# A change to a kernel

A Trainium2 kernel in raw Bass. Each change is traced through the code before it is run; then its result is given, and at the end why.

## The inputs

From the reference program:

~~~python
kernel_name = 'mk_vit_tower_cls_d1_tok_img1024_r4_1208ae'
~~~

The reference program's inputs, by name, type and shape:

~~~text
x: float32 [8, 64, 256, 4]
cls_tok: float32 [1, 1, 256]
L0_tok_Wq_w: float32 [64, 64]
L0_tok_Wq_b: float32 [64]
L0_tok_Wk_w: float32 [64, 64]
L0_tok_Wk_b: float32 [64]
L0_tok_Wv_w: float32 [64, 64]
L0_tok_Wv_b: float32 [64]
L0_tok_w_bias: float32 [256, 256]
L0_tok_out_w: float32 [256, 256]
L0_tok_out_b: float32 [256]
L0_tok_ln_g: float32 [256]
L0_tok_ln_b: float32 [256]
L0_tok_local_mask: bool [256, 256]
L0_attn_w_qkv: float32 [256, 3072]
L0_attn_reattn_w: float32 [16, 16]
L0_attn_ln_gamma: float32 [16]
L0_attn_ln_beta: float32 [16]
L0_attn_w_out: float32 [1024, 256]
L0_attn_b_out: float32 [256]
L0_ffn_w_gate: float32 [1024, 256]
L0_ffn_w_up: float32 [1024, 256]
L0_ffn_w_down: float32 [256, 1024]
~~~

## The kernel

This version passes the check below. Parts that the changes do not touch are left out, as marked.

~~~python
from contextlib import ExitStack
import concourse.bass as bass
from concourse import mybir
F32 = mybir.dt.float32
BF16 = mybir.dt.bfloat16
U8 = mybir.dt.uint8
U32 = mybir.dt.uint32
ALU = mybir.AluOpType
ACT = mybir.ActivationFunctionType
AX = mybir.AxisListType.X
P = 128
B = 8
T = 256
TT = T // P
M = 256
MC = M // P
# ... lines 17 to 19 left out
HP = H // 2
# ... lines 21 to 31 left out
NO = HP // 2
FI = 1024
# ... lines 34 to 38 left out
QMAX = 127.0
QEPS = 1e-5
# ... lines 41 to 52 left out
        self.sem, self.n = sem, len(steps)
        self.order = {s: i + 1 for i, s in enumerate(steps)}
        assert len(self.order) == self.n
    def at(self, b, step):
        return b * self.n + self.order[step]
    def before(self, b, step):
        return b * self.n + self.order[step] - 1
def is_(b, n):
    return isinstance(b, int) and b == n
def build(nc, t):
    with ExitStack() as ctx:
        def sb(name, shape, dt=F32):
            return ctx.enter_context(nc.sbuf_tensor(name, shape, dt))
        def sem(name):
            return ctx.enter_context(nc.semaphore(name))
        def stage(name, steps):
            return Stage(sem(name), steps)
# ... lines 70 to 92 left out
        w_gate = sb("w_gate", [P, MC, FI], BF16)
        w_up = sb("w_up", [P, MC, FI], BF16)
# ... lines 95 to 100 left out
        xt = sb("xt", [P, MC, T])
        xr = sb("xr", [P, TT, M])
        kv = sb("kv", [P, TT, MC, 2, P])
        th = sb("th", [P, MC, T])
# ... lines 105 to 135 left out
        sqb = sb("sqb", [P, 2, 1024])
# ... lines 137 to 154 left out
        obias = sb("obias", [P, HP])
        ot = sb("ot", [P, HP, T + 1])
        otc = sb("otc", [P, HP, B])
# ... lines 158 to 162 left out
        rs_f = sb("rs_f", [P, TT])
        xf = xn
# ... lines 165 to 172 stand in the diff
        s2 = sb("s2", [P, TT])
        s2u = sb("s2u", [P, TT])
        cd = sb("cd", [P, TT])
# ... lines 176 to 179 left out
        big = [ctx.enter_context(nc.psum_tensor(f"big{i}", [P, 1024], F32)) for i in range(3)]
        small = ctx.enter_context(nc.psum_tensor("small", [P, 1024], F32))
        bank = [big[2][:, 0:512], big[2][:, 512:1024], small[:, 0:512], small[:, 512:1024]]
        projected = [big[2], small]
        def mix_place(n):
            return big[(n + 2) % 3]
# ... lines 186 to 192 stand in the diff
        s_w3 = sem("s_w3")
        s_xt = sem("s_xt")
        s_xr = sem("s_xr")
        s_pg = [sem(f"s_pg{hf}") for hf in range(2)]
        s_sh = [[sem(f"s_sh{slot}{part}") for part in range(2)] for slot in range(2)]
# ... lines 198 to 208 stand in the diff
        setup_dve = stage("setup_dve", [
            "ones", "nh", "er", "ack", "hbq", "cst", "cag", "cve", "wb", "cn", "ct",
# ... lines 211 to 213 left out
        setup_act = stage("setup_act", ["ew", "qc"])
        setup_pe = stage("setup_pe", ["ct", "q", "k", "v", "z", "tot"])
        setup_pool = stage("setup_pool", ["crs"] + [(x, i) for i in range(3) for x in ("r", "w", "c")])
        pairs, grps, mixes = range(HP), range(NGRP), range(NMIX)
        pe_a = stage("pe_a", [("kv", 0), ("kv", 1), "q", "den", "num", "h", "xt"])
        act_a = stage("act_a", [("ek", 0), ("ek", 1), "tanh", "xt"])
        dve_a = stage("dve_a", [("kv", 0), ("kv", 1), "rd", "t", "y", "h1", ("st", 0), ("st", 1), ("ag", 0),
                                ("ag", 1), "ve", ("n", 0), ("n", 1), ("st2", 0), ("st2", 1), ("ag2", 0),
                                ("ag2", 1), "ve2", ("n2", 0), ("n2", 1)])
        pool_a = stage("pool_a", ["res", ("ekv", 0), ("ekv", 1), "rs", "g", "b", "rs2"])
        pool_h = stage("pool_h", ["hold"])
        pool_x = stage("pool_x", ["xnv"])
        pool_r = stage("pool_r", [x for n in mixes for x in [(y, n) for y in ("x", "yy", "w")]
                                  + (["qx", "qyy", "qw", "cyy", "cw"] if n == 4 else [])])
        pe_s = stage("pe_s", [("qk", 0), "class", ("s", 0), ("qk", 1)]
                     + [x for p in pairs[1:] for x in ([("qk", p + 1)] if p < HP - 1 else []) + [("s", p)]] + ["pt"])
        act_s = stage("act_s", [("q", 0)] + [x for p in pairs for x in
# ... lines 231 to 257 left out
        ff = ffn_stages("f", TT)
        fc = ffn_stages("fc", 1)
# ... lines 260 to 294 left out
        def _(sp):
            def load(b):
# ... lines 297 to 300 left out
                if not is_(b, 0):
                    sp.dma_start(xt[:], t["x_t"][b]).then_inc(s_xt, 16)
# ... lines 303 to 322 left out
            def store(b):
                for tt in range(TT):
                    sp.wait_ge(ff["dve"].sem, ff["dve"].at(b, ("o", tt)))
# ... lines 326 to 335 left out
            sp.dma_start(xt[:], t["x_t"][0]).then_inc(s_xt, 16)
# ... lines 337 to 351 left out
            sp.wait_ge(fc["dve"].sem, fc["dve"].at(0, ("o", 0)))
            sp.dma_start(out_d[:, 0, :], h3[0:B, 0, :]).then_inc(s_out, 16)
            sp.wait_ge(s_out, 16 * (B * TT + 1))
# ... lines 355 to 363 stand in the diff
                    last.then_inc(pe_a.sem, 1)
            def mixer_q(b):
                if not is_(b, 0):
                    pe.wait_ge(dve_s.sem, dve_s.at(b - 1, "pckt"))
                for c in range(MC):
                    last = mm(bank[2][:, c * T:(c + 1) * T], w_q_tok[:], xt[:, c, :], start=True, stop=True)
                last.then_inc(pe_a.sem, 1)
            def mixer_sums(b):
                pe.wait_ge(act_a.sem, act_a.at(b, ("ek", 1)))
                pe.wait_ge(dve_a.sem, dve_a.at(b, ("kv", 1)))
                if not is_(b, 0) and not is_(b, 1):
                    pe.wait_ge(act_o.sem, act_o.at(b - 2, ("o", 1, NO - 1)))
# ... lines 376 to 383 left out
            def mixer_out(b):
                pe.wait_ge(dve_a.sem, dve_a.at(b, "y"))
                pe.wait_ge(act_a.sem, act_a.at(b, "tanh"))
# ... lines 387 to 393 left out
            def mixer_turn(b):
                for tt in range(TT):
# ... lines 396 to 398 left out
                    for c in range(MC):
# ... lines 400 to 406 stand in the diff
                    pe.wait_ge(setup_dve.sem, setup_dve.at(0, "mean"))
                def class_scores():
                    if not is_(b, 0):
                        pe.wait_ge(dve_r.sem, dve_r.at(b - 1, ("a", NMIX - 3)))
                    for it in range(TT):
                        for c in range(MC):
                            mm(big[1][:, it * H:(it + 1) * H], xnt[:, c, it * P:(it + 1) * P],
                               u_q[:, c, :], start=(c == 0), stop=(c == MC - 1))
                    for c in range(MC):
                        last = mm(big[1][0:H, 64:64 + T], u_k[:, c, :], xnt[:, c, :],
                                  start=(c == 0), stop=(c == MC - 1))
                    last.then_inc(pe_s.sem, 1)
                def qk(p):
                    if p >= 2:
                        pe.wait_ge(act_s.sem, act_s.at(b, ("q", p - 2)))
                    elif p == 1:
# ... lines 423 to 432 left out
                def dots(p):
                    pe.wait_ge(act_s.sem, act_s.at(b, ("q", p)))
                    if p >= 2:
                        pe.wait_ge(act_s.sem, act_s.at(b, ("e", p - 2)))
                    elif p == 1:
                        pe.wait_ge(dve_s.sem, dve_s.at(b, "sq"))
                    elif not is_(b, 0):
                        pe.wait_ge(dve_r.sem, dve_r.at(b - 1, ("a", NMIX - 1)))
                    for it in range(TT):
                        for j in range(2):
                            last = mm(big[p % 2][:, (j * TT + it) * T:(j * TT + it + 1) * T],
# ... lines 444 to 449 left out
                if first_project:
                    first_project()
                dots(0)
                qk(1)
# ... lines 454 to 459 stand in the diff
                pe.wait_ge(dve_s.sem, dve_s.at(b, "sq"))
# ... lines 461 to 478 left out
            def mix_heads(b, n):
                it, jt, hf = group(n)
# ... lines 481 to 487 stand in the diff
                        pe.wait_ge(dve_a.sem, dve_a.at(b + 1, "y"))
                    else:
                        pe.wait_ge(act_o.sem, act_o.at(b - 1, ("o", 1, NO - 1)))
# ... lines 491 to 494 left out
                for i in range(IB // 2):
                    ib = hf * (IB // 2) + i
                    for half in ((0, 64), (64, P)):
                        j = slice(it * T + jt * P + half[0], it * T + jt * P + half[1])
                        for k_hi in range(2):
                            rows = slice(k_hi * 64, k_hi * 64 + 64)
                            last = mm(mix_place(n)[half[0]:half[1], k_hi * 512 + i * 64:k_hi * 512 + (i + 1) * 64],
                                      pg[rows, ib, j], w_rows[rows, it, ib, :], start=True, stop=True)
                last.then_inc(pe_r.sem, 1)
            def values(b, tt, hf):
                if (tt, hf) == (0, 0):
                    pe.wait_ge(pool_x.sem, pool_x.at(b, "xnv"))
                    if not is_(b, 0):
                        pe.wait_ge(ff["dve"].sem, ff["dve"].at(b - 1, ("o", 0)))
                elif (tt, hf) == (0, 1):
                    if not is_(b, 0):
                        pe.wait_ge(ff["dve"].sem, ff["dve"].at(b - 1, ("o", 1)))
# ... lines 512 to 522 left out
            def attend(b, it, g):
                cols = slice(0, P + 2) if it == 0 else mixed(it)
                n = cols.stop - cols.start
                if g == 0:
                    pe.wait_ge(dve_r.sem, dve_r.at(b, "ca" if it == 0 else ("a", NMIX - 1)))
                    if it == 0:
                        if is_(b, 0):
                            pe.wait_ge(setup_dve.sem, setup_dve.at(0, "one_col"))
                        pe.wait_ge(act_v.sem, act_v.at(b, (1, 1)))
                if it == 1 and g == 1 and not is_(b, B - 1) and not is_(b, B - 2):
                    pe.wait_ge(dve_a.sem, dve_a.at(b + 2, ("kv", 0)))
                if it == 0 and g == 1 and not is_(b, B - 1):
                    pe.wait_ge(act_a.sem, act_a.at(b + 1, "xt"))
                if g >= 2:
                    pe.wait_ge(act_o.sem, act_o.at(b, ("o", it, g - 2)))
                for q in range(2):
                    for j in range(2):
                        h = 4 * g + 2 * q + j
                        for jt in range(TT):
                            last = mm(o_bank(it, g)[j * DH:(j + 1) * DH, q * T:q * T + n],
                                      v[:, jt, h * DH:(h + 1) * DH], an[:, jt, h // 2, cols, h % 2],
                                      start=(jt == 0), stop=(jt == TT - 1))
                last.then_inc(pe_o.sem, 1)
            def project(b, it):
                pe.wait_ge(act_o.sem, act_o.at(b, ("o", it, NO - 1)))
                if it == 1 and not is_(b, B - 1):
                    pe.wait_ge(dve_s.sem, dve_s.at(b + 1, "pckt"))
                    if not is_(b, B - 2):
                        pe.wait_ge(act_a.sem, act_a.at(b + 2, "tanh"))
                dst = bank[2][:, it * M:(it + 1) * M]
                for p in range(HP):
                    mm(dst, ot[:, p, in_ot(it)], w_out[:, p, :], start=(p == 0), stop=False)
# ... lines 555 to 578 stand in the diff
                                          w[:, c, hf * 512:(hf + 1) * 512], start=(c == 0), stop=(c == MC - 1))
                        last.then_inc(st["pe"].sem, 1)
                def turn_h(tt):
                    pe.wait_ge(st["dve"].sem, st["dve"].at(b, ("r2", tt)))
                    if tt and not is_(b, B - 1):
                        pe.wait_ge(act_v.sem, act_v.at(b + 1, (0, 0)))
                    elif tt:
                        pe.wait_ge(st["dve"].sem, st["dve"].at(b, ("o", tt - 1)))
                    elif st is fc:
                        pe.wait_ge(ff["dve"].sem, ff["dve"].at(B - 1, ("o", 1)))
                    for k in range(FK):
                        last = nc.tensor.transpose(bank3_bf[:, k * P:k * P + rows], hq[0:rows, k * P:(k + 1) * P],
                                                   ident_bf[0:rows, 0:rows])
                    last.then_inc(st["pe"].sem, 1)
                def down(tt):
                    pe.wait_ge(st["act"].sem, st["act"].at(b, ("ht", tt)))
                    for k in range(FK):
                        last = mm(bank[3][0:rows, 0:M], hqt[:, k, 0:rows], w_down[:, k, :],
                                  start=(k == 0), stop=(k == FK - 1))
                    last.then_inc(st["pe"].sem, 1)
                return turn_x, gate_up, turn_h, down
# ... lines 600 to 633 left out
            def iteration(b, do_scores, do_mixer):
                mix_heads(b, 3)
                if not is_(b, 0):
                    ffn(b - 1, ff, P, TT)[-1](1)
# ... lines 638 to 645 left out
                if do_scores:
                    mixer_turn(b + 1)
                attend(b, 0, 0)
# ... lines 649 to 667 stand in the diff
                project(b, 1)
                turn_h(0)
                if do_mixer:
                    mixer_out(b + 2)
                down(0)
                turn_x(1)
                gate_up(1)
                if do_scores:
                    begin_mixing(b + 1)
                turn_h(1)
                if not do_scores:
                    down(1)
            pe.wait_ge(s_w1, 16 * len(SETUP_MIXER))
            mixer_kv(0)
# ... lines 682 to 684 left out
            mixer_out(0)
            setup_class_qk()
# ... lines 687 to 695 stand in the diff
            begin_mixing(0)
            iteration(0, True, True)
# ... lines 698 to 705 left out
            turn_x, gate_up, turn_h, down = ffn(0, fc, B, 1)
            turn_x(0)
            gate_up(0)
            turn_h(0)
            down(0)
        @block.scalar
        def _(act):
            A = nc.scalar.activation
            def mixer_tanh(b):
# ... lines 715 to 719 left out
                A(th[:], bank[2][:, :].rearrange("p (c l) -> p c l", c=MC), ACT.Tanh, bias=half_bq[:, 0:1],
                  scale=0.5).then_inc(act_a.sem, 1)
            def mixer_exp(b):
                for st in range(TT):
                    act.wait_ge(dve_a.sem, dve_a.at(b, ("kv", st)))
                    A(kv[:, st, :, 0, :], kv[:, st, :, 0, :], ACT.Exp).then_inc(act_a.sem, 1)
            def mixer_turned(b):
                act.wait_ge(pe_a.sem, pe_a.at(b, "xt"))
                if not is_(b, 0):
                    act.wait_ge(pe_s.sem, pe_s.at(b - 1, ("s", HP - 1)))
                    act.wait_ge(pool_x.sem, pool_x.at(b - 1, "xnv"))
                A(xnt[:], bank[2][:, :].rearrange("p (c l) -> p c l", c=MC), ACT.Copy).then_inc(act_a.sem, 1)
            def scores(b, before_last=None):
                def q(p):
                    act.wait_ge(pe_s.sem, pe_s.at(b, ("qk", p)))
                    A(qk_t[:, p % 2, :, :], projected[p % 2][:, :].rearrange("p (w l) -> p w l", w=2)[:, :, 0:T],
                      ACT.Copy).then_inc(act_s.sem, 1)
                q(0)
                for p in pairs:
                    g = p // 2
                    if p < HP - 1:
                        q(p + 1)
                    elif before_last:
                        before_last()
                    act.wait_ge(dve_s.sem, dve_s.at(b, ("nb", p)))
                    if not (is_(b, 0) and g < 2):
                        act.wait_ge(s_sh[g % 2][p % 2], 16 * 2 * (b * 2 + g // 2))
                    for j in range(2):
                        for it in range(TT):
                            h = 2 * p + j
                            last = A(pst[:, g % 2, h % GH, it * T:(it + 1) * T],
                                     big[p % 2][:, (j * TT + it) * T:(j * TT + it + 1) * T], ACT.Exp,
                                     bias=nb[:, h, it:it + 1], scale=SCALE, accum_out=sums[:, h, it:it + 1])
                    last.then_inc(act_s.sem, 1)
                    act.wait_ge(dve_s.sem, dve_s.at(b, ("d", p)))
                    hs = slice(2 * p, 2 * p + 2)
                    A(eck[:, hs, :], dck[:, hs, :], ACT.Exp).then_inc(act_s.sem, 1)
                act.wait_ge(dve_s.sem, dve_s.at(b, "nq"))
                if not is_(b, 0):
                    act.wait_ge(pe_r.sem, pe_r.at(b - 1, "ca"))
                A(pq[:], sqc[:], ACT.Exp, bias=nq[:, 0:1], scale=SCALE, accum_out=sumq[:, 0:1]).then_inc(act_s.sem, 1)
            def square(b, n):
# ... lines 762 to 764 left out
                if n < 2 and not is_(b, 0):
                    act.wait_ge(ff["dve"].sem, ff["dve"].at(b - 1, ("r2", n)))
                A(sqb[:, n % 2, :], mix_place(n)[:, :], ACT.Square, scale=0.5).then_inc(act_r.sem, 1)
            def root(b, n):
# ... lines 769 to 771 left out
                A(y0[:, n % 2, :], var[:, n % 2, :], ACT.Ln, bias=eps_re[:, 0:1]).then_inc(act_r.sem, 1)
                act.wait_ge(act_r.sem, act_r.at(b, ("ln", n)))
                A(y0[:, n % 2, :], y0[:, n % 2, :], ACT.Exp, scale=-0.5).then_inc(act_r.sem, 1)
            def begin_mixing(b):
# ... lines 776 to 781 left out
                A(s257, bank[2][0:H, 64:64 + T + 1], ACT.Square, scale=0.5).then_inc(act_r.sem, 1)
                square(b, 1)
            def mix(b, do_scores):
                for n in mixes[1:]:
# ... lines 786 to 792 left out
                    elif n == 3:
                        act.wait_ge(pe_r.sem, pe_r.at(b, "cv"))
                        A(cvar, bank[3][0:H, 0:T + 1], ACT.Identity, bias=eps_re[0:H, 0:1]).then_inc(act_r.sem, 1)
                        A(cln, bank[3][0:H, 0:T + 1], ACT.Ln, bias=eps_re[0:H, 0:1]).then_inc(act_r.sem, 1)
                        act.wait_ge(act_r.sem, act_r.at(b, "cln"))
                        A(cln, cln, ACT.Exp, scale=-0.5).then_inc(act_r.sem, 1)
                        act.wait_ge(dve_r.sem, dve_r.at(b, "qv"))
                        A(qln[:], qvar[:], ACT.Ln, bias=eps_re[:, 0:1]).then_inc(act_r.sem, 1)
                        act.wait_ge(act_r.sem, act_r.at(b, "qln"))
                        A(qy0[:], qln[:], ACT.Exp, scale=-0.5).then_inc(act_r.sem, 1)
# ... lines 803 to 810 left out
            def attend(b, it, g):
                act.wait_ge(pe_o.sem, pe_o.at(b, ("o", it, g)))
                if g == 0 and not is_(b, 0):
                    act.wait_ge(pool_o.sem, pool_o.at(b - 1, "oc"))
                    act.wait_ge(pe_o.sem, pe_o.at(b - 1, ("out", it)))
                if it == 0:
                    for q in range(2):
                        p = 2 * g + q
                        last = A(obias[:, p:p + 1], o_bank(it, g)[:, q * T + ONE:q * T + ONE + 1], ACT.Copy,
                                 scale=beta[:, p:p + 1])
                    last.then_inc(act_o.sem, 1)
                    act.wait_ge(act_o.sem, act_o.at(b, ("ob", g)))
                dst = slice(0, P + 1) if it == 0 else in_ot(it)
                n = dst.stop - dst.start
                for q in range(2):
                    p = 2 * g + q
                    last = A(ot[:, p, dst], o_bank(it, g)[:, q * T:q * T + n], ACT.Identity, bias=obias[:, p:p + 1],
                             scale=gamma[:, p:p + 1])
                last.then_inc(act_o.sem, 1)
            def values(b, tt, hf):
                if (tt, hf) == (0, 0) and not is_(b, 0):
                    act.wait_ge(pe_o.sem, pe_o.at(b - 1, ("o", 1, NO - 1)))
                act.wait_ge(pe_v.sem, pe_v.at(b, (tt, hf)))
# ... lines 834 to 846 stand in the diff
                if tt:
                    act.wait_ge(st["pe"].sem, st["pe"].at(b, ("dn", tt - 1)))
                A(hqt[:, :, 0:rows], bank3_bf[:, 0:FK * P].rearrange("p (k l) -> p k l", k=FK)[:, :, 0:rows],
                  ACT.Copy).then_inc(st["act"].sem, 1)
            def iteration(b, do_scores, do_mixer):
                mix(b, do_scores)
                if do_scores:
# ... lines 854 to 870 stand in the diff
            for dst, src in SETUP_ACT:
# ... lines 872 to 875 left out
            A(ew_t[:], ew_t[:], ACT.Exp).then_inc(setup_act.sem, 1)
# ... lines 877 to 879 left out
            A(v[:, 0, :], big[0][:, :], ACT.Copy).then_inc(setup_act.sem, 1)
            mixer_turned(0)
            scores(0)
# ... lines 883 to 887 left out
                iteration(b, True, True)
# ... lines 889 to 895 stand in the diff
            V = nc.vector
            def norm_stats(b, st, src, rows, tiles, stats, mv, ve, names):
                s, a, e = names
                c, r = slice(tiles[0], tiles[-1] + 1), slice(0, rows)
                for tt in tiles:
                    V.bn_stats(stats[r, tt, :], src[r, tt, :]).then_inc(st.sem, 1)
                dve.wait_ge(st.sem, st.at(b, (s, tiles[-1])))
                V.memset(ve[r, c], 0.0)
                for tt in tiles:
                    V.bn_aggr(mv[r, tt, :], stats[r, tt, :]).then_inc(st.sem, 1)
                dve.wait_ge(st.sem, st.at(b, (a, tiles[-1])))
                V.tensor_scalar(ve[r, c], mv[r, c, 1], EPS_LN, None, ALU.add).then_inc(st.sem, 1)
            def norm_apply(b, st, src, dst, rows, tiles, mv, rs, pool_st, pool_step):
                dve.wait_ge(pool_st.sem, pool_st.at(b, pool_step))
                r = slice(0, rows)
                for tt in tiles:
                    V.tensor_scalar(dst[r, tt, :], src[r, tt, :], mv[r, tt, 0:1], rs[r, tt:tt + 1],
                                    ALU.subtract, ALU.mult).then_inc(st.sem, 1)
            def mixer_in(b):
                if not is_(b, 0):
                    dve.wait_ge(pe_a.sem, pe_a.at(b - 1, "num"))
                for st in range(TT):
                    dve.wait_ge(pe_a.sem, pe_a.at(b, ("kv", st)))
                    V.tensor_tensor(kv[:, st, :, :, :].rearrange("p c a d -> p c (a d)"),
                                    bank[st][:, :].rearrange("p (c x) -> p c x", c=MC),
                                    b_kv[:, :].unsqueeze(1).to_broadcast([P, MC, 2 * P]), ALU.add)\
                        .then_inc(dve_a.sem, 1)
            def mixer_y(b):
# ... lines 924 to 929 left out
                dve.wait_ge(act_a.sem, act_a.at(b, "tanh"))
# ... lines 931 to 936 left out
            def mixer_out(b):
# ... lines 938 to 941 left out
                V.tensor_tensor(h2[:].rearrange("p t m -> p (t m)"), bank[2][:, :],
                                xr[:].rearrange("p t m -> p (t m)"), ALU.add).then_inc(dve_a.sem, 1)
                dve.wait_ge(dve_a.sem, dve_a.at(b, "h1"))
                norm_stats(b, dve_a, h2, P, range(TT), st_a, mv_a, ve_a, ("st", "ag", "ve"))
            def mixer_first_norm(b):
                norm_apply(b, dve_a, h2, h2, P, range(TT), mv_a, rs_a, pool_a, "rs")
            def mixer_stats(b):
                dve.wait_ge(pool_a.sem, pool_a.at(b, "b"))
# ... lines 950 to 956 stand in the diff
                    .then_inc(dve_s.sem, 1)
                V.tensor_copy(sqc[:, 0:T], big[1][0:H, 64:64 + T]).then_inc(dve_s.sem, 1)
# ... lines 959 to 962 left out
                if first:
                    first()
                def total(p):
                    hs = slice(2 * p, 2 * p + 2)
                    dve.wait_ge(act_s.sem, act_s.at(b, ("eck", p)))
                    V.tensor_tensor(pst[:, p // 2 % 2, 2 * (p % 2):2 * (p % 2) + 2, SUM:SUM + TT],
                                    sums[:, hs, :], eck[:, hs, :], ALU.add).then_inc(dve_s.sem, 1)
# ... lines 970 to 978 left out
                for p in pairs:
                    hs = slice(2 * p, 2 * p + 2)
                    dve.wait_ge(pe_s.sem, pe_s.at(b, ("s", p)))
                    V.reduce_max(mx[:, hs, :], big[p % 2][:, :].rearrange("p (h t l) -> p h t l", h=2, t=TT), AX)\
# ... lines 983 to 985 left out
                                           op0=ALU.mult, op1=ALU.min).then_inc(dve_s.sem, 1)
# ... lines 987 to 992 stand in the diff
                        finish_group(p // 2 - 1)
                    if p in between:
                        between[p]()
                total(HP - 1)
                finish_group(NGRP - 1)
                dve.wait_ge(act_s.sem, act_s.at(b, "eq"))
# ... lines 999 to 1013 left out
            def mix(b, do_scores):
# ... lines 1015 to 1027 left out
                for n in mixes:
# ... lines 1029 to 1037 left out
                    V.scalar_tensor_tensor(out=rstd[:, n % 2, :], in0=nww[:, n % 2, :], scalar=-3.0, in1=y0[:, n % 2, :],
                                           op0=ALU.add, op1=ALU.mult).then_inc(dve_r.sem, 1)
# ... lines 1040 to 1060 left out
            def project(b, it):
                dve.wait_ge(pe_o.sem, pe_o.at(b, ("out", it)))
                if it == 0:
                    dve.wait_ge(pool_h.sem, pool_h.at(b, "hold"))
                    if not is_(b, 0):
                        dve.wait_ge(s_out, 16 * TT * b)
                V.tensor_tensor(h3[:, it, :], bank[2][:, it * M:(it + 1) * M], hold[:, it, :], ALU.add)\
                    .then_inc(dve_o.sem, 1)
# ... lines 1069 to 1071 left out
            def ffn_norm(b, st, rows, tt):
                s, r, c = st["dve"], slice(0, rows), slice(tt, tt + 1)
                if st is ff and tt == 0 and not is_(b, B - 1):
                    dve.wait_ge(pe_a.sem, pe_a.at(b + 1, "xt"))
                norm_apply(b, s, h3, xf, rows, [tt], mv_f, rs_f, st["pool"], ("rs", tt))
                dve.wait_ge(s.sem, s.at(b, ("n", tt)))
                V.tensor_reduce(am[r, c], xf[r, tt, :], AX, ALU.max, apply_absolute_value=True).then_inc(s.sem, 1)
                dve.wait_ge(s.sem, s.at(b, ("am", tt)))
                V.tensor_scalar(am[r, c], am[r, c], QEPS, 1.0 / QMAX, ALU.max, ALU.mult).then_inc(s.sem, 1)
                dve.wait_ge(s.sem, s.at(b, ("amc", tt)))
                V.reciprocal(sx[r, c], am[r, c]).then_inc(s.sem, 1)
            def ffn_quant(b, st, rows, tt):
                s, r, c = st["dve"], slice(0, rows), slice(tt, tt + 1)
                dve.wait_ge(s.sem, s.at(b, ("sx", tt)))
                if not is_(b, 0):
                    dve.wait_ge(st["pe"].sem, st["pe"].at(b - 1, ("xt", tt)))
                V.tensor_scalar(xf[r, tt, :], xf[r, tt, :], sx[r, c], ROUND, ALU.mult, ALU.add)\
                    .then_inc(s.sem, 1)
# ... lines 1090 to 1100 stand in the diff
                ffn_quant(b, st, rows, tt)
                if after:
                    after()
            def ffn_h(b, st, rows, tt, between=None, after_hh=None, after_ah=None):
                s, r, c = st["dve"], slice(0, rows), slice(tt, tt + 1)
# ... lines 1106 to 1115 stand in the diff
                    after_hh()
                dve.wait_ge(s.sem, s.at(b, ("hh", tt)))
                V.tensor_reduce(ah[r, c], w, AX, ALU.max, apply_absolute_value=True).then_inc(s.sem, 1)
# ... lines 1119 to 1129 stand in the diff
                V.tensor_scalar(w, w, s2u[r, c], ROUND, ALU.mult, ALU.add).then_inc(s.sem, 1)
                dve.wait_ge(s.sem, s.at(b, ("r1", tt)))
                if tt:
                    dve.wait_ge(st["pe"].sem, st["pe"].at(b, ("ht", tt - 1)))
                V.tensor_scalar(hq[r, :], w, ROUND, None, ALU.subtract).then_inc(s.sem, 1)
            def ffn_out(b, st, rows, tt):
                s, r = st["dve"], slice(0, rows)
                dve.wait_ge(st["pe"].sem, st["pe"].at(b, ("dn", tt)))
                V.scalar_tensor_tensor(out=h3[r, tt, :], in0=bank[3][r, 0:M], scalar=cd[r, tt:tt + 1],
                                       in1=h3[r, tt, :], op0=ALU.mult, op1=ALU.add).then_inc(s.sem, 1)
            def iteration(b, do_scores, do_mixer):
                mix(b, do_scores)
                h3_0 = dve_o.sem, dve_o.at(b, ("h3", 0))
                if do_scores:
# ... lines 1144 to 1157 stand in the diff
                ffn_stats(b, ff, P, 1, (dve_o.sem, dve_o.at(b, ("h3", 1))))
                if do_scores:
                    row_scales(b + 1, 0)
                ffn_norm(b, ff, P, 1)
                ffn_quant(b, ff, P, 1)
                ffn_out(b, ff, P, 0)
                if do_scores:
                    row_scales(b + 1, 1)
                if do_mixer:
                    mixer_out(b + 2)
                ffn_h(b, ff, P, 1, None, (lambda: mixer_first_norm(b + 2)) if do_mixer else None,
                      (lambda: variance(b + 1, 0)) if do_scores else None)
                if not do_scores:
                    ffn_out(b, ff, P, 1)
# ... lines 1172 to 1238 left out
            then(V.tensor_tensor(v_gamma, bank[3][:, 0:HP], gamma[:], ALU.mult))
            then(V.tensor_tensor(vbt[:, :, H], bank[3][:, 0:HP], beta[:], ALU.mult))
            done("vg")
            then(V.tensor_tensor(vbt[:, :, 0:H], sel, v_gamma.unsqueeze(2).to_broadcast([P, HP, H]), ALU.mult))
            dve.wait_ge(s_w3, 16 * len(SETUP_FFN))
            for i in range(3):
                then(V.tensor_reduce(w_mean[:, i:i + 1], raw[i], mybir.AxisListType.XY, ALU.add,
# ... lines 1246 to 1248 left out
            then(V.tensor_scalar(w_mean[:], bank[3][:, M:M + 3], 1.0 / (FI * M), None, ALU.mult))
            done("mean")
# ... lines 1251 to 1258 stand in the diff
            mixer_out(1)
            mixer_first_norm(1)
# ... lines 1261 to 1268 left out
            V.tensor_tensor(h3[0:B, 0, :], bank[2][0:B, 0:M], cls_row[0:B, :], ALU.add).then_inc(dve_c.sem, 1)
            ffn_x(0, fc, B, 0, (dve_c.sem, dve_c.at(0, "h3")))
            ffn_h(0, fc, B, 0)
            ffn_out(0, fc, B, 0)
        @block.gpsimd
        def _(pool):
# ... lines 1275 to 1280 left out
            def power(b, st, src, ve, rs, rows, c, step):
                pool.wait_ge(src.sem, src.at(b, step))
                G.tensor_tensor(rs[0:rows, c], ve[0:rows, c], neg_half[0:rows, c], ALU.pow).then_inc(st.sem, 1)
            def residual(b):
# ... lines 1285 to 1287 left out
                G.tensor_tensor(xr[:], xr[:], tok_out_b[:].unsqueeze(1).to_broadcast([P, TT, M]), ALU.add)\
                    .then_inc(pool_a.sem, 1)
            def mixer_values(b):
                for st in range(TT):
                    pool.wait_ge(act_a.sem, act_a.at(b, ("ek", st)))
                    G.tensor_tensor(kv[:, st, :, 1, :], kv[:, st, :, 1, :], kv[:, st, :, 0, :], ALU.mult)\
# ... lines 1294 to 1300 stand in the diff
                pool.wait_ge(pool_a.sem, pool_a.at(b, "g"))
                G.tensor_tensor(h2[:], h2[:], tok_b[:].unsqueeze(1).to_broadcast([P, TT, M]), ALU.add)\
                    .then_inc(pool_a.sem, 1)
            def mixer_norm(b):
                power(b, pool_a, dve_a, ve_a, rs_a, P, slice(0, TT), "ve2")
            def copy_xn(b):
                pool.wait_ge(act_a.sem, act_a.at(b, "xt"))
# ... lines 1308 to 1312 left out
            def newton(b, n):
                x, w, y = nwx[:, n % 2, :], nww[:, n % 2, :], y0[:, n % 2, :]
                pool.wait_ge(dve_r.sem, dve_r.at(b, ("v", n)))
                G.tensor_tensor(x, var[:, n % 2, :], eps_re[:, 0:1].to_broadcast([P, 64]), ALU.add)\
# ... lines 1317 to 1321 left out
            def newton_class(b):
                pool.wait_ge(dve_r.sem, dve_r.at(b, "qv"))
                G.tensor_tensor(qx[:], qvar[:], eps_re[:, 0:1].to_broadcast([P, TT]), ALU.add).then_inc(pool_r.sem, 1)
# ... lines 1325 to 1351 left out
            def class_columns(b):
                pool.wait_ge(act_o.sem, act_o.at(b, ("o", 0, NO - 1)))
# ... lines 1354 to 1356 left out
                G.tensor_copy(ackc[:, bass.ds(b, 1)], ack[:, T:T + 1]).then_inc(pool_o.sem, 1)
# ... lines 1358 to 1366 stand in the diff
                if do_scores:
                    copy_xn(b + 1)
                class_columns(b)
                power(b, ff["pool"], ff["dve"], ve_f, rs_f, P, slice(0, 1), ("ve", 0))
                if do_scores:
                    class_probability(b + 1)
                if do_mixer:
                    residual(b + 2)
                    mixer_values(b + 2)
                if do_scores:
                    keep(b + 1)
                power(b, ff["pool"], ff["dve"], ve_f, rs_f, P, slice(1, 2), ("ve", 1))
                if do_scores:
                    scale_weights(b + 1)
                if do_mixer:
                    mixer_out(b + 2)
            pool.wait_ge(setup_dve.sem, setup_dve.at(0, "cve"))
            G.tensor_tensor(rs_f[:, 0:1], ve_f[:, 0:1], neg_half[:, 0:1], ALU.pow).then_inc(setup_pool.sem, 1)
# ... lines 1385 to 1391 stand in the diff
            for i, w in enumerate((w_gate, w_up, w_down)):
                G.tensor_scalar(raw[i], raw[i], w_scale[:, i:i + 1], ROUND, ALU.mult, ALU.add)\
                    .then_inc(setup_pool.sem, 1)
                pool.wait_ge(setup_pool.sem, setup_pool.at(0, ("r", i)))
                G.tensor_scalar(raw[i], raw[i], -ROUND, 1.0, ALU.add, ALU.mult).then_inc(setup_pool.sem, 1)
# ... lines 1397 to 1462 left out
~~~

## The check

Each version is built for the chip and then run in the instruction-level simulator with its race detector on. The run must end, and the outputs must be finite and agree with the reference within bounds. A version can fail by a data race, a semaphore race, a deadlock, NaN or inf, wrong values, a read of memory that it has not written, or a refusal by the build. The simulator fills memory that was never written with NaN and refuses most reads of bytes that still belong to an earlier tile.

## Change 1, to the kernel above

~~~diff
--- before.py
+++ after.py
@@ -165,8 +165,6 @@
         am = sb("am", [P, TT])
         sx = sb("sx", [P, TT])
         cg = sb("cg", [P, TT])
-        cg_half = sb("cg_half", [P, TT])
-        cgu = sb("cgu", [P, TT])
         ah = sb("ah", [P, TT])
         hm = sb("hm", [P, TT])
         cu = sb("cu", [P, TT])
@@ -186,7 +184,10 @@
         def o_bank(it, g):
             return bank[(3, 2)[g % 2] if it == 0 else (3, 0)[g % 2]]
         bank3_bf = bank[3].bitcast(BF16)
+        bank2_bf = bank[2].bitcast(BF16)
         big0_bf = big[0][:, :].bitcast(BF16)
+        def turned_x(ahead):
+            return bank2_bf[:, T * 2:T * 2 + MC * P] if ahead else big0_bf[:, 0:MC * P]
         s_w1 = sem("s_w1")
         s_w = sem("s_w")
         s_w2 = sem("s_w2")
@@ -198,11 +199,11 @@
         s_out = sem("s_out")
         def ffn_stages(tag, tiles):
             each = range(tiles)
-            x_part = ["st", "ag", "ve", "n", "am", "amc", "sx", "q1", "q2", "cg", "cgh", "cu", "cgu"]
-            h_part = ["t", "hh", "ah", "th", "s2", "s2u", "cd", "r1", "r2"]
+            x_part = ["st", "ag", "ve", "n", "am", "amc", "sx", "q1", "q2", "cg", "cu"]
+            h_part = ["hh", "ah", "th", "s2", "s2u", "cd", "r1", "r2"]
             return dict(
                 pe=stage(f"pe_{tag}", [(x, tt) for tt in each for x in ("xt", "g", "gu", "ht", "dn")]),
-                act=stage(f"act_{tag}", [(x, tt) for tt in each for x in ("xt", "tanh", "ht")]),
+                act=stage(f"act_{tag}", [(x, tt) for tt in each for x in ("xt", "silu", "ht")]),
                 dve=stage(f"dve_{tag}", [(x, 0) for x in x_part + h_part] + [(x, tt) for tt in each[1:] for x in x_part]
                           + [("o", 0)] + [(x, tt) for tt in each[1:] for x in h_part + ["o"]]),
                 pool=stage(f"pool_{tag}", [("rs", tt) for tt in each]))
@@ -355,9 +356,9 @@
         @block.tensor
         def _(pe):
             mm = nc.tensor.matmul
-            def mixer_kv(b):
+            def mixer_kv(b, tiles=range(TT)):
                 pe.wait_ge(s_xt, 16 * (b + 1))
-                for st in range(TT):
+                for st in tiles:
                     for c in range(MC):
                         last = mm(bank[st][:, c * T:(c + 1) * T], xt[:, c, st * P:(st + 1) * P], w_kv_tok[:],
                                   start=True, stop=True)
@@ -400,7 +401,7 @@
                         last = mm(bank[2][:, c * T + tt * P:c * T + (tt + 1) * P],
                                   xn[:, tt, c * P:(c + 1) * P], to_place[:], start=True, stop=True)
                 last.then_inc(pe_a.sem, 1)
-            def scores(b, first_project=None):
+            def scores(b, first_project=None, before_last=None):
                 pe.wait_ge(act_a.sem, act_a.at(b, "xt"))
                 if is_(b, 0):
                     pe.wait_ge(dve_a.sem, dve_a.at(b, "h1"))
@@ -454,6 +455,8 @@
                 for p in pairs[1:]:
                     if p < HP - 1:
                         qk(p + 1)
+                    elif before_last:
+                        before_last()
                     dots(p)
             def turn_class(b):
                 pe.wait_ge(dve_s.sem, dve_s.at(b, ("pck", NGRP - 1)))
@@ -481,7 +484,10 @@
                 if n >= 3:
                     pe.wait_ge(dve_r.sem, dve_r.at(b, ("a", n - 3)))
                 elif n and not is_(b, 0):
-                    pe.wait_ge(ff["dve"].sem, ff["dve"].at(b - 1, (("t", "hh")[n - 1], 1)))
+                    if n == 1:
+                        pe.wait_ge(ff["act"].sem, ff["act"].at(b - 1, ("silu", 1)))
+                    else:
+                        pe.wait_ge(ff["dve"].sem, ff["dve"].at(b - 1, ("hh", 1)))
                 elif n == 0:
                     pe.wait_ge(act_s.sem, act_s.at(b, ("e", HP - 1)))
                     if not is_(b, B - 1):
@@ -555,24 +561,24 @@
                 mm(dst, ack[:, it * P:(it + 1) * P], z_cls[:], start=False, stop=True).then_inc(pe_o.sem, 1)
             def ffn(b, st, rows, tiles):
                 def turn_x(tt):
+                    ahead = st is ff and tt == 0 and not is_(b, B - 1)
                     if tt:
                         pe.wait_ge(st["dve"].sem, st["dve"].at(b, ("hh", tt - 1)))
                     elif st is fc:
                         pe.wait_ge(ff["dve"].sem, ff["dve"].at(B - 1, ("hh", 1)))
-                    elif not is_(b, B - 1):
-                        pe.wait_ge(act_s.sem, act_s.at(b + 1, ("e", HP - 2)))
                     pe.wait_ge(st["dve"].sem, st["dve"].at(b, ("q2", tt)))
                     for c in range(MC):
-                        last = nc.tensor.transpose(big0_bf[:, c * P:c * P + rows],
+                        last = nc.tensor.transpose(turned_x(ahead)[:, c * P:c * P + rows],
                                                    xq[0:rows, tt, c * P:(c + 1) * P], ident_bf[0:rows, 0:rows])
                     last.then_inc(st["pe"].sem, 1)
-                def gate_up(tt):
+                def gate_up(tt, parts=(0, 1)):
                     pe.wait_ge(st["act"].sem, st["act"].at(b, ("xt", tt)))
                     if st is ff and tt == 0 and is_(b, 0):
                         pe.wait_ge(setup_pool.sem, setup_pool.at(0, ("c", 2)))
-                    for k, w in enumerate((w_gate, w_up)):
-                        if k and st is ff and tt == 0 and not is_(b, B - 1):
-                            pe.wait_ge(act_s.sem, act_s.at(b + 1, ("e", HP - 1)))
+                    for k in parts:
+                        w = (w_gate, w_up)[k]
+                        if st is ff and tt == 0 and not is_(b, B - 1):
+                            pe.wait_ge(act_s.sem, act_s.at(b + 1, ("e", HP - 2 + k)))
                         for hf in range(2):
                             for c in range(MC):
                                 last = mm(big[k][0:rows, hf * 512:(hf + 1) * 512], xqt[:, c, tt * P:tt * P + rows],
@@ -649,19 +655,26 @@
                 attend(b, 0, 1)
                 attend(b, 0, 2)
                 attend(b, 0, 3)
+                turn_x, gate_up, turn_h, down = ffn(b, ff, P, TT)
+                def before_last():
+                    turn_x(0)
+                    if do_mixer:
+                        mixer_kv(b + 2, [0])
                 if do_scores:
-                    scores(b + 1, lambda: project(b, 0))
+                    scores(b + 1, lambda: project(b, 0), before_last)
+                    if do_mixer:
+                        mixer_kv(b + 2, [1])
                 else:
                     project(b, 0)
-                turn_x, gate_up, turn_h, down = ffn(b, ff, P, TT)
-                turn_x(0)
-                gate_up(0)
+                    turn_x(0)
+                attend(b, 1, 0)
+                gate_up(0, [0])
+                attend(b, 1, 1)
+                gate_up(0, [1])
                 if do_scores:
                     turn_class(b + 1)
-                if do_mixer:
-                    mixer_kv(b + 2)
-                for g in range(NO):
-                    attend(b, 1, g)
+                attend(b, 1, 2)
+                attend(b, 1, 3)
                 if do_mixer:
                     mixer_q(b + 2)
                     mixer_sums(b + 2)
@@ -687,9 +700,9 @@
             mixer_turn(0)
             setup_class_value()
             setup_totals()
-            scores(0)
+            scores(0, None, lambda: mixer_kv(1, [0]))
+            mixer_kv(1, [1])
             turn_class(0)
-            mixer_kv(1)
             mixer_q(1)
             mixer_sums(1)
             mixer_out(1)
@@ -834,13 +847,16 @@
                 A(v[:, tt, hf * 512:(hf + 1) * 512], bank[3][:, :], ACT.Copy).then_inc(act_v.sem, 1)
             def ffn_x(b, st, rows, tt):
                 act.wait_ge(st["pe"].sem, st["pe"].at(b, ("xt", tt)))
+                ahead = st is ff and tt == 0 and not is_(b, B - 1)
                 A(xqt[:, :, tt * P:tt * P + rows],
-                  big0_bf[:, 0:MC * P].rearrange("p (c l) -> p c l", c=MC)[:, :, 0:rows],
+                  turned_x(ahead).rearrange("p (c l) -> p c l", c=MC)[:, :, 0:rows],
                   ACT.Copy).then_inc(st["act"].sem, 1)
-            def ffn_tanh(b, st, rows, tt):
+            def ffn_silu(b, st, rows, tt):
+                if tt == 0:
+                    nc.scalar.preload_act_table_set("silu_and_others")
                 act.wait_ge(st["pe"].sem, st["pe"].at(b, ("g", tt)))
-                act.wait_ge(st["dve"].sem, st["dve"].at(b, ("cgh", tt)))
-                A(sqb[0:rows, tt, :], big[0][0:rows, :], ACT.Tanh, scale=cg_half[0:rows, tt:tt + 1])\
+                act.wait_ge(st["dve"].sem, st["dve"].at(b, ("cg", tt)))
+                A(sqb[0:rows, tt, :], big[0][0:rows, :], ACT.Silu, scale=cg[0:rows, tt:tt + 1])\
                     .then_inc(st["act"].sem, 1)
             def ffn_h(b, st, rows, tt):
                 act.wait_ge(st["pe"].sem, st["pe"].at(b, ("ht", tt)))
@@ -854,17 +870,16 @@
                     scores(b + 1, lambda: ffn_x(b, ff, P, 0))
                 else:
                     ffn_x(b, ff, P, 0)
-                ffn_tanh(b, ff, P, 0)
-                attend(b, 1, 0)
                 if do_mixer:
                     mixer_exp(b + 2)
-                for g in range(1, NO):
+                ffn_silu(b, ff, P, 0)
+                for g in range(NO):
                     attend(b, 1, g)
                 if do_mixer:
                     mixer_tanh(b + 2)
                 ffn_h(b, ff, P, 0)
                 ffn_x(b, ff, P, 1)
-                ffn_tanh(b, ff, P, 1)
+                ffn_silu(b, ff, P, 1)
                 if do_scores:
                     begin_mixing(b + 1)
                 ffn_h(b, ff, P, 1)
@@ -889,7 +904,7 @@
             iteration(B - 2, True, False)
             iteration(B - 1, False, False)
             ffn_x(0, fc, B, 0)
-            ffn_tanh(0, fc, B, 0)
+            ffn_silu(0, fc, B, 0)
             ffn_h(0, fc, B, 0)
         @block.vector
         def _(dve):
@@ -950,7 +965,7 @@
                 norm_stats(b, dve_a, h2, P, range(TT), st_a, mv_a, ve_a, ("st2", "ag2", "ve2"))
             def mixer_norm(b):
                 norm_apply(b, dve_a, h2, xn, P, range(TT), mv_a, rs_a, pool_a, "rs2")
-            def scores(b, first=None, between={}):
+            def scores(b, first=None, between={}, after_last=None):
                 dve.wait_ge(pe_s.sem, pe_s.at(b, "class"))
                 V.tensor_scalar(nsck[:].rearrange("p h t -> p t h"),
                                 big[1][:, 0:TT * H].rearrange("p (t h) -> p t h", t=TT), -SCALE, None, ALU.mult)\
@@ -987,6 +1002,8 @@
                     dve.wait_ge(dve_s.sem, dve_s.at(b, ("nb", p)))
                     V.tensor_tensor(dck[:, hs, :], nb[:, hs, :], nsck[:, hs, :], ALU.subtract)\
                         .then_inc(dve_s.sem, 1)
+                    if p == HP - 1 and after_last:
+                        after_last()
                     if p:
                         total(p - 1)
                     if p and p % 2 == 0:
@@ -1090,11 +1107,7 @@
                 dve.wait_ge(s.sem, s.at(b, ("q1", tt)))
                 V.tensor_scalar(xq[r, tt, :], xf[r, tt, :], ROUND, None, ALU.subtract).then_inc(s.sem, 1)
                 V.tensor_tensor(cg[r, c], am[r, c], w_mean[r, 0:1], ALU.mult).then_inc(s.sem, 1)
-                dve.wait_ge(s.sem, s.at(b, ("cg", tt)))
-                V.tensor_scalar(cg_half[r, c], cg[r, c], 0.5, None, ALU.mult).then_inc(s.sem, 1)
                 V.tensor_tensor(cu[r, c], am[r, c], w_mean[r, 1:2], ALU.mult).then_inc(s.sem, 1)
-                dve.wait_ge(s.sem, s.at(b, ("cu", tt)))
-                V.tensor_tensor(cgu[r, c], cg_half[r, c], cu[r, c], ALU.mult).then_inc(s.sem, 1)
             def ffn_x(b, st, rows, tt, before, after=None):
                 ffn_stats(b, st, rows, tt, before)
                 ffn_norm(b, st, rows, tt)
@@ -1106,10 +1119,7 @@
                 w = sqb[r, tt, :]
                 if between:
                     between()
-                dve.wait_ge(st["act"].sem, st["act"].at(b, ("tanh", tt)))
-                V.scalar_tensor_tensor(out=w, in0=w, scalar=1.0, in1=big[0][r, :], op0=ALU.add, op1=ALU.mult)\
-                    .then_inc(s.sem, 1)
-                dve.wait_ge(s.sem, s.at(b, ("t", tt)))
+                dve.wait_ge(st["act"].sem, st["act"].at(b, ("silu", tt)))
                 dve.wait_ge(st["pe"].sem, st["pe"].at(b, ("gu", tt)))
                 V.tensor_tensor(w, big[1][r, :], w, ALU.mult).then_inc(s.sem, 1)
                 if after_hh:
@@ -1119,11 +1129,11 @@
                 if after_ah:
                     after_ah()
                 dve.wait_ge(s.sem, s.at(b, ("ah", tt)))
-                V.tensor_scalar(hm[r, c], ah[r, c], cgu[r, c], QEPS, ALU.mult, ALU.max).then_inc(s.sem, 1)
+                V.tensor_scalar(hm[r, c], ah[r, c], cu[r, c], QEPS, ALU.mult, ALU.max).then_inc(s.sem, 1)
                 dve.wait_ge(s.sem, s.at(b, ("th", tt)))
                 V.reciprocal(s2[r, c], hm[r, c]).then_inc(s.sem, 1)
                 dve.wait_ge(s.sem, s.at(b, ("s2", tt)))
-                V.tensor_scalar(s2u[r, c], s2[r, c], QMAX, cgu[r, c], ALU.mult, ALU.mult).then_inc(s.sem, 1)
+                V.tensor_scalar(s2u[r, c], s2[r, c], QMAX, cu[r, c], ALU.mult, ALU.mult).then_inc(s.sem, 1)
                 V.tensor_scalar(cd[r, c], hm[r, c], 1.0 / QMAX, w_mean[r, 2:3], ALU.mult, ALU.mult)\
                     .then_inc(s.sem, 1)
                 dve.wait_ge(s.sem, s.at(b, ("s2u", tt)))
@@ -1144,14 +1154,12 @@
                     def first():
                         project(b, 0)
                         ffn_stats(b, ff, P, 0, h3_0)
-                    scores(b + 1, first, {0: lambda: ffn_norm(b, ff, P, 0), 1: lambda: ffn_quant(b, ff, P, 0)})
+                    scores(b + 1, first, {0: lambda: ffn_norm(b, ff, P, 0), 1: lambda: ffn_quant(b, ff, P, 0)},
+                           (lambda: mixer_in(b + 2)) if do_mixer else None)
                 else:
                     project(b, 0)
                     ffn_x(b, ff, P, 0, h3_0)
-                if do_mixer:
-                    ffn_h(b, ff, P, 0, lambda: mixer_in(b + 2))
-                else:
-                    ffn_h(b, ff, P, 0)
+                ffn_h(b, ff, P, 0)
                 if do_mixer:
                     mixer_y(b + 2)
                 project(b, 1)
@@ -1251,8 +1259,7 @@
             then(V.tensor_scalar(w_mean[:], w_mean[:], QEPS, None, ALU.max))
             done("meanc")
             then(V.reciprocal(w_scale, w_mean[:]))
-            scores(0)
-            mixer_in(1)
+            scores(0, None, {}, lambda: mixer_in(1))
             mixer_y(1)
             row_scales(0, 0)
             row_scales(0, 1)
@@ -1294,7 +1301,6 @@
                         .then_inc(pool_a.sem, 1)
             def mixer_out(b):
                 power(b, pool_a, dve_a, ve_a, rs_a, P, slice(0, TT), "ve")
-            def mixer_affine(b):
                 pool.wait_ge(dve_a.sem, dve_a.at(b, ("n", 1)))
                 G.tensor_tensor(h2[:], h2[:], tok_g[:].unsqueeze(1).to_broadcast([P, TT, M]), ALU.mult)\
                     .then_inc(pool_a.sem, 1)
@@ -1358,9 +1364,7 @@
             def iteration(b, do_scores, do_mixer):
                 for n in mixes:
                     newton(b, n)
-                    if n == 0 and do_scores:
-                        mixer_affine(b + 1)
-                    elif n == 3 and do_scores:
+                    if n == 3 and do_scores:
                         mixer_norm(b + 1)
                     elif n == 4:
                         newton_class(b)
@@ -1385,7 +1389,6 @@
             residual(0)
             mixer_values(0)
             mixer_out(0)
-            mixer_affine(0)
             mixer_norm(0)
             keep(0)
             pool.wait_ge(setup_dve.sem, setup_dve.at(0, "wsc"))
~~~

### Trace

1. Hunks in order.
 - Buffers `cg_half`, `cgu` go.
 - `bank2_bf` and `turned_x` are new: bank 2 for an early tile, `big0_bf` otherwise.
 - `ffn_stages` loses `cgh`, `cgu`, `t`; `tanh` becomes `silu`.
 - `mixer_kv` takes `tiles`; PE `scores` takes `before_last`.
 - `mix_heads` n=1 waits on `("silu", 1)`.
 - `turn_x` loses its `("e", HP - 2)` wait; `gate_up` takes `parts` and waits on `e` per part.
 - PE `iteration` and setup move `turn_x(0)`, `mixer_kv`, `attend(b, 1, g)`, `gate_up(0)`.
 - ACT: `ffn_x` source, Silu with a table preload, `mixer_exp` before `ffn_silu`.
 - DVE: `after_last` runs `mixer_in`; fewer scale operations.
 - Pool: `mixer_affine` joins `mixer_out`.

2. Stage counts. The x part has 11 names: st, ag, ve, n, am, amc, sx, q1, q2, cg, cu. After the edit `ffn_quant` increments q1, q2, cg, cu, and the rest are incremented in the stats and norm code. The h part has 8: hh, ah, th, s2, s2u, cd, r1, r2. `ffn_h` increments eight times in that order. The tile order (x0, h0, x1, o0, h1, o1) matches the DVE iteration. The ACT stage still has three steps per tile. The counts close.

3. Arithmetic. Before: `(tanh(cg*g/2)+1)*g*u`, later multiplied by `cgu = 0.5*cg*cu`. Since silu(cg*g) = 0.5*cg*g*(1+tanh(cg*g/2)), the new `w = silu(cg*g)*u` needs only `cu`. `hm`, `s2u` both use `cu`. `cd` depends on `hm`, as before. Equal up to the Silu table's error.

4. Does anything read `cu` or `cg` too early? ACT waits on `("cg", tt)`. DVE's `hm` follows a wait on `("ah", tt)`, a larger count on the same semaphore than `cu`, so the written column is complete. The next `b` rewrites `cg` only after DVE passed `("silu", tt)`. Closed.

5. `mix_heads` n=1 writes `mix_place(1)` = big[0]. Its last reader was DVE's `t`; that operation is gone, so Silu is the only reader, and `("silu", 1)` covers it. n=2 writes big[1], read by `hh`. `turn_x(1)` writes `big0_bf` after `("hh", 0)`, itself after silu 0. Closed.

6. Addresses of the early transpose. `T * 2` = 512 bf16 elements, `MC * P` = 256, so bytes 1024 to 1535 of bank 2, fp32 columns 256 to 383. `v[:, tt, hf*512...]` and `h // 2` give H = 16, HP = 8, NO = 4. Odd `qk(p)` uses `projected[1]` = small; ACT reads `[0:T]` of each half, that is bank 2 columns 0 to 255 and bank 3 columns 0 to 255. No byte overlap with 256 to 383. Each transposed run is 128 elements on a 4-byte boundary, which the Trainium skill (PSUM) says lands correctly. The transpose clears written bits of the bank, but `qk(7)` is already a finished group, and data are kept.

7. Is that transpose ordered with ACT's `q(7)`? PE issues `qk(7)`, `dots(6)`, then `before_last()`. `dots(6)` waits on `("q", 6)` and `("e", 4)`. `turn_x(0)` waits only on `("q2", 0)`, produced at DVE p=1. ACT runs `q(7)` at p=6, after `e(5)`. Nothing makes the transpose wait for `q(7)`, since the removed `e(6)` wait was the one that implied it. So a PE write and an ACT read of different columns of bank 2 are unordered. The Trainium skill (PSUM) says that accesses by two engines to one bank and quadrant at the same time collide, whatever the columns.

8. Would they meet in time? `dots(6)` can go once `q(6)` and `e(4)` are done, while ACT still has the four Exp instructions of `e(5)` and an `eck` before `q(7)`. The two transposes are 128 columns each and would normally be over by then. By bytes there is no race; by bank alone this is an open hazard whose overlap in time is unlikely. It stays as the main risk.

9. Other users of bank 2. `project(b, 0)` wrote columns 0 to 255; DVE read them before producing `h3`, which precedes `q2`. `attend(b, 0, 1)` and `(b, 0, 3)` used columns up to 385; `project` waits on `("o", 0, NO - 1)`. After the transpose, ACT `ffn_x` reads it at p=7; `gate_up(0, [0])` waits on `("xt", 0)` before `turn_class` and `mixer_q` follow. Closed.

10. `mixer_kv(b+2, [0])` writes bank 0, last used by `qk(6)`; `dots(6)` waited on `q(6)`. Part [1] writes bank 1 after `dots(7)`; same cover. The `s_xt` wait needs the SP load, whose gating lines are left out. Steps kv 0 and kv 1 increment in order.

11. DVE `mixer_in(b+2)` at p=7 waits on `("kv", 1)`. PE issues that after `dots(7)`, which needs q(7), e(5) and, via ACT, no DVE work beyond `nb(5)`. DVE is already past `s(7)`. The mixer's old readers of `kv` are covered by `("num")` of the previous sample. `total(6)`, `finish_group` and the rest of DVE's `scores` are delayed. ACT's e(7) needs `nb(7)`, already issued. No cycle. At setup the same chain runs with sample 1.

12. Reordered PE tail, b=0: `attend(0,1,0)` in bank 3, free since `dots(7)` waited on q(7). `gate_up(0,[0])` waits on e(6), with big[0] then free. `attend(0,1,1)` in bank 0 waits on DVE kv 0 of sample 2. `gate_up(0,[1])` waits on e(7). `attend(0,1,2)` waits on ACT `("o",1,0)`, which follows mixer_exp (needs DVE kv) and silu 0 (needs `g`, already issued). No cycle. For b=6 and b=7, `attend` skips the kv wait; b=6 has bank 0 free after q(6). b=7 takes the old `big0_bf` path, with no removed wait.

13. ACT p=7: `ffn_x` waits on `("xt", 0)`, issued by PE before `dots(7)`, so it does not block on e(7). Exp, then Silu, then Copy or Identity: the Trainium skill (ScalarE) lists Silu and keeps cheap functions in all sets. A load for a function missing from the active set would be inserted at the build. Whether the builder knows `silu_and_others` is not shown.

14. Pool: `mixer_out(b+2)` now also waits on `("n", 1)` of b+2. DVE's `mixer_first_norm(b+2)` runs in `ffn_h(1)` after `hh`, needing only Pool's earlier `rs` and PE/ACT work that precedes. `keep(b+1)` is issued earlier, and DVE's `mixer_out(b+2)` waits for its `hold` before it overwrites h2, so the previous contents are copied. Order rs, g, b is preserved. The Pool call for sample 1 lies in left-out lines.

15. Weighing. Counts, arithmetic, byte hazards and cycles close. The riskiest access is the early transpose in bank 2 beside ACT's `q(7)`: columns are disjoint and `turned_x(ahead)` starts at 512 bf16, but the bank is shared without an order. `e(5)` standing ahead of `q(7)` makes a meeting in time unlikely. The forecast is a pass, with a data race by bank conflict as the alternative.

Verdict before the run: it passes the check (chance of passing: 62 in 100).

### Result

The version failed with a data race.

~~~text
PsumBankConflict: PSUM bank conflict (core 0): Activation READ(small) and the earlier PE WRITE(small) both use PSUM bank 6, partitions 0-31, and nothing orders them: the earlier instruction is PE instruction #529 and engine Activation is only synchronized with PE instructions through #523.
Prior Instruction I-1034 :  PE Matmult out=[dt.bfloat16@small_set+640:[[2048, 128], [1, 128]]] in=[dt.bfloat16@ident_bf_set:[[128, 128], [1, 128]], dt.bfloat16@xq_set+128:[[512, 128], [1, 128]]] start_tensor_calc=True stop_tensor_calc=True is_transpose=True tile_size=(128, 128) tile_position=(0, 0)  update:S[pe_f]++1
Current Instruction I-5447 : ACT Activation wait:S[pe_s]>=33 out=[dt.float32@qk_t_set+512:[[1024, 128], [1, 512]]] in=[dt.float32@small_set:[[1024, 128], [512, 2], [1, 256]], 0, 1, 0] func=ActivationFunctionType.Copy  update:S[act_s]++1
~~~

## Trying a fix

Step 7 found it. PE #529 is `turn_x(0)`'s second transpose (`small_set+640` = 512 + 128); Activation's read at `S[pe_s]>=33` (18 + 15) is sample 1's `q(7)`, synchronized only through #523. The removed `("e", HP - 2)` wait covered it; a wait on `("q", HP - 1)` suffices.

~~~diff
--- before.py
+++ after.py
@@ -567,4 +567,6 @@
                     elif st is fc:
                         pe.wait_ge(ff["dve"].sem, ff["dve"].at(B - 1, ("hh", 1)))
+                    elif ahead:
+                        pe.wait_ge(act_s.sem, act_s.at(b + 1, ("q", HP - 1)))
                     pe.wait_ge(st["dve"].sem, st["dve"].at(b, ("q2", tt)))
                     for c in range(MC):
~~~

The wait orders the early transposes after ACT's `q(7)` read of bank 2. It adds no cycle: `qk(7)` is already issued, `q(7)` stands before `e(6)` and before `ffn_x` on ACT, and `dots(7)` needs the same count anyway. No stage count or buffer changes. The remaining risk is a second bank conflict or a deadlock in the reordered tail that the stop hid, above all around `turn_class` and the left-out waits of the `xt` load. Chance of passing: 85 in 100.

The patched version passed the check.

The patched version passes the check, which confirms the missing order; it was not run on a chip. The wait names the read itself, so it cures the fault and keeps the call ahead of `dots(7)`. The transposes, and `mixer_kv(b + 2, [0])` queued behind them, can no longer precede `q(7)`.

## Why change 1 failed

The PSUM page of the Trainium skill guards PSUM by bank and quadrant, so disjoint columns need an order too. Before the change `turn_x(0)` followed `scores`, hence `dots(7)` and its wait for `q(7)`, and wrote `big0_bf`.

A chip would be exposed too: that page has simultaneous accesses raise `PSUM_COLLISION`, with wrong reads. Whether the two would meet in time was not run.

The trace in hindsight. Step 7 reached the exact pair and the rule. Step 8 then dismissed it: "By bytes there is no race; by bank alone this is an open hazard whose overlap in time is unlikely." It assumed that a likely gap in time counts as order. Step 7's own finding that nothing waits for `q(7)` already decided the case. Step 15 repeated the slip by treating the hazard as an alternative.

Step 7 also called the removed `("e", HP - 2)` wait "the one that implied" `q(7)`. That wait does imply it, since ACT issues `q(7)` before `e(6)`, but it was not the only one: `dots(7)` stood ahead of the call and had already waited for `q(7)`. Removing the wait alone would not have lost the order; moving the call ahead of `dots(7)` lost the rest.

Step 11 has a harmless slip: it says that `q(7)` needs no DVE work beyond `nb(5)`. ACT waits for `("d", 5)` ahead of `eck(5)`, which stands before `q(7)`. DVE issues that operation before it reaches `mixer_in`, so there is still no cycle.

To carry over. When a PSUM write moves in a bank and quadrant where another engine accesses any columns, find semaphore waits, direct or through other engines, that order the two accesses. Disjoint columns or a probable time gap do not supply one.
